# Moving the last part's table accumulation from the Vector engine to a ScalarE staging copy plus GpSimd adds

A Trainium2 kernel in raw Bass, reviewed for correctness before it was run.

## The reference

~~~python
import numpy as np
import jax
import jax.numpy as jnp
def _softmax(x, axis=-1):
    return jax.nn.softmax(x, axis=axis)
def _gelu(x):
    return jax.nn.gelu(x, approximate=True)
def _silu(x):
    return jax.nn.silu(x)
def _sigmoid(x):
    return jax.nn.sigmoid(x)
def _layernorm(x, axis=-1, eps=1e-05):
    m = jnp.mean(x, axis=axis, keepdims=True)
    v = jnp.var(x, axis=axis, keepdims=True)
    return (x - m) / jnp.sqrt(v + eps)
def _scatter_add(tgt, idx, src, axis=0):
    return tgt.at[idx].add(src)
def _segment_sum(src, seg, n):
    return jax.ops.segment_sum(src, seg, n)
kernel_name = 'mk_gnn_ffn_d1_gnn_r8_a1a64c'
def setup_inputs(seed: int=0):
    np.random.seed(seed)
    _w = jnp.asarray
    def _rec_inputs():
        import jax
        import jax.numpy as jnp
        _gk = jax.random.key(seed)
        x = -0.0003713 + 1 * jax.random.normal(jax.random.fold_in(_gk, 1), (12500, 256), jnp.float32)
        _s = jax.random.randint(jax.random.fold_in(_gk, 2), (100000,), 0, 12500, jnp.int32)
        _d = jax.random.randint(jax.random.fold_in(_gk, 3), (100000,), 0, 12500, jnp.int32)
        _loop = jnp.arange(12500, dtype=jnp.int32)
        src = jnp.concatenate([_s, _d, _loop])
        dst = jnp.concatenate([_d, _s, _loop])
        _o = jnp.argsort(dst, stable=True)
        src = src[_o]
        dst = dst[_o]
        edge_attr_32 = 0.000189758 + 1.00013 * jax.random.normal(jax.random.fold_in(_gk, 11), (212500, 32), jnp.float32)
        return (x, src, dst, edge_attr_32)
    x, src, dst, edge_attr_32 = _rec_inputs()
    def _L0_gnn_setup():
        import jax, jax.numpy as jnp
        import numpy as np
        N_NODES = 6250
        N_EDGES = 200000
        IN_CH = 256
        ADAPTER = 64
        EDGE_DIM = 32
        key = jax.random.key(seed)
        ks = jax.random.split(key, 12)
        s = lambda k, shape: jax.random.normal(k, shape, dtype=jnp.float32) * 0.05
        x = jax.random.normal(ks[0], (N_NODES, IN_CH), dtype=jnp.float32)
        edge_index = jax.random.randint(ks[1], (2, N_EDGES), 0, N_NODES, dtype=jnp.int64)
        edge_attr = jax.random.normal(ks[2], (N_EDGES, EDGE_DIM), dtype=jnp.float32)
        return {'x': x, 'edge_index': edge_index, 'edge_attr': edge_attr, 'W_down': s(ks[3], (ADAPTER, IN_CH)), 'b_down': jnp.zeros((ADAPTER,), jnp.float32), 'W_time': s(ks[4], (ADAPTER, EDGE_DIM)), 'b_time': jnp.zeros((ADAPTER,), jnp.float32), 'W_fusion': s(ks[5], (ADAPTER, 2 * ADAPTER)), 'b_fusion': jnp.zeros((ADAPTER,), jnp.float32), 'W_up': s(ks[6], (IN_CH, ADAPTER)), 'b_up': jnp.zeros((IN_CH,), jnp.float32)}
    _L0_gnn_all = _L0_gnn_setup()
    _L0_gnn_in = {k: v for k, v in _L0_gnn_all.items() if k in ('W_down', 'b_down', 'W_time', 'b_time', 'W_fusion', 'b_fusion', 'W_up', 'b_up')}
    del _L0_gnn_all
    def _L0_ffn_setup():
        import jax, jax.numpy as jnp
        import numpy as np
        B, A = (512, 8)
        IN, OUT = (256, 256)
        SH1, SH2 = (256, 128)
        EH1, EH2 = (128, 64)
        E, TOPK = (4, 2)
        def _shared_mlp(x, W1, b1, W2, b2, W3, b3):
            h = jax.nn.relu(x @ W1 + b1)
            h = jax.nn.relu(h @ W2 + b2)
            return h @ W3 + b3
        def _experts_mlp(x, eW1, eb1, eW2, eb2, eW3, eb3):
            h = jax.nn.relu(jnp.einsum('baf,efh->ebah', x, eW1) + eb1[:, None, None, :])
            h = jax.nn.relu(jnp.einsum('ebah,ehg->ebag', h, eW2) + eb2[:, None, None, :])
            o = jnp.einsum('ebag,ego->ebao', h, eW3) + eb3[:, None, None, :]
            return jnp.moveaxis(o, 0, -1)
        key = jax.random.key(seed)
        ks = jax.random.split(key, 16)
        s = 0.05
        return {'x': jax.random.normal(ks[0], (B, A, IN), jnp.float32), 'sW1': jax.random.normal(ks[1], (IN, SH1), jnp.float32) * s, 'sb1': jnp.zeros((SH1,), jnp.float32), 'sW2': jax.random.normal(ks[2], (SH1, SH2), jnp.float32) * s, 'sb2': jnp.zeros((SH2,), jnp.float32), 'sW3': jax.random.normal(ks[3], (SH2, OUT), jnp.float32) * s, 'sb3': jnp.zeros((OUT,), jnp.float32), 'eW1': jax.random.normal(ks[4], (E, IN, EH1), jnp.float32) * s, 'eb1': jnp.zeros((E, EH1), jnp.float32), 'eW2': jax.random.normal(ks[5], (E, EH1, EH2), jnp.float32) * s, 'eb2': jnp.zeros((E, EH2), jnp.float32), 'eW3': jax.random.normal(ks[6], (E, EH2, OUT), jnp.float32) * s, 'eb3': jnp.zeros((E, OUT), jnp.float32), 'gW': jax.random.normal(ks[7], (IN, E), jnp.float32) * s, 'gb': jnp.zeros((E,), jnp.float32)}
    _L0_ffn_all = _L0_ffn_setup()
    _L0_ffn_in = {k: v for k, v in _L0_ffn_all.items() if k in ('sW1', 'sb1', 'sW2', 'sb2', 'sW3', 'sb3', 'eW1', 'eb1', 'eW2', 'eb2', 'eW3', 'eb3', 'gW', 'gb')}
    del _L0_ffn_all
    return {'x': x, 'src': src, 'dst': dst, 'edge_attr_32': edge_attr_32, 'L0_gnn_W_down': _L0_gnn_in['W_down'], 'L0_gnn_b_down': _L0_gnn_in['b_down'], 'L0_gnn_W_time': _L0_gnn_in['W_time'], 'L0_gnn_b_time': _L0_gnn_in['b_time'], 'L0_gnn_W_fusion': _L0_gnn_in['W_fusion'], 'L0_gnn_b_fusion': _L0_gnn_in['b_fusion'], 'L0_gnn_W_up': _L0_gnn_in['W_up'], 'L0_gnn_b_up': _L0_gnn_in['b_up'], 'L0_ffn_sW1': _L0_ffn_in['sW1'], 'L0_ffn_sb1': _L0_ffn_in['sb1'], 'L0_ffn_sW2': _L0_ffn_in['sW2'], 'L0_ffn_sb2': _L0_ffn_in['sb2'], 'L0_ffn_sW3': _L0_ffn_in['sW3'], 'L0_ffn_sb3': _L0_ffn_in['sb3'], 'L0_ffn_eW1': _L0_ffn_in['eW1'], 'L0_ffn_eb1': _L0_ffn_in['eb1'], 'L0_ffn_eW2': _L0_ffn_in['eW2'], 'L0_ffn_eb2': _L0_ffn_in['eb2'], 'L0_ffn_eW3': _L0_ffn_in['eW3'], 'L0_ffn_eb3': _L0_ffn_in['eb3'], 'L0_ffn_gW': _L0_ffn_in['gW'], 'L0_ffn_gb': _L0_ffn_in['gb']}
def reference(x, src, dst, edge_attr_32, L0_gnn_W_down, L0_gnn_b_down, L0_gnn_W_time, L0_gnn_b_time, L0_gnn_W_fusion, L0_gnn_b_fusion, L0_gnn_W_up, L0_gnn_b_up, L0_ffn_sW1, L0_ffn_sb1, L0_ffn_sW2, L0_ffn_sb2, L0_ffn_sW3, L0_ffn_sb3, L0_ffn_eW1, L0_ffn_eb1, L0_ffn_eW2, L0_ffn_eb2, L0_ffn_eW3, L0_ffn_eb3, L0_ffn_gW, L0_ffn_gb):
    import jax
    import jax.numpy as jnp
    def _L0_gnn_ref(x, edge_index, edge_attr, W_down, b_down, W_time, b_time, W_fusion, b_fusion, W_up, b_up):
        import jax, jax.numpy as jnp
        import numpy as np
        N_NODES = 6250
        N_EDGES = 200000
        IN_CH = 256
        ADAPTER = 64
        EDGE_DIM = 32
        n = x.shape[0]
        node_feat = jax.nn.relu(x @ W_down.T + b_down)
        time_feat = jax.nn.relu(edge_attr @ W_time.T + b_time)
        src = edge_index[0]
        sums = jax.ops.segment_sum(time_feat, src, num_segments=n)
        counts = jax.ops.segment_sum(jnp.ones((time_feat.shape[0],), jnp.float32), src, num_segments=n)
        node_time_feat = sums / jnp.maximum(counts, 1.0)[:, None]
        combined = jnp.concatenate([node_feat, node_time_feat], axis=-1)
        fused = jax.nn.relu(combined @ W_fusion.T + b_fusion)
        out = fused @ W_up.T + b_up
        return x + out
    def _L0_ffn_ref(x, sW1, sb1, sW2, sb2, sW3, sb3, eW1, eb1, eW2, eb2, eW3, eb3, gW, gb):
        import jax, jax.numpy as jnp
        import numpy as np
        B, A = (512, 8)
        IN, OUT = (256, 256)
        SH1, SH2 = (256, 128)
        EH1, EH2 = (128, 64)
        E, TOPK = (4, 2)
        def _shared_mlp(x, W1, b1, W2, b2, W3, b3):
            h = jax.nn.relu(x @ W1 + b1)
            h = jax.nn.relu(h @ W2 + b2)
            return h @ W3 + b3
        def _experts_mlp(x, eW1, eb1, eW2, eb2, eW3, eb3):
            h = jax.nn.relu(jnp.einsum('baf,efh->ebah', x, eW1) + eb1[:, None, None, :])
            h = jax.nn.relu(jnp.einsum('ebah,ehg->ebag', h, eW2) + eb2[:, None, None, :])
            o = jnp.einsum('ebag,ego->ebao', h, eW3) + eb3[:, None, None, :]
            return jnp.moveaxis(o, 0, -1)
        all_out = _experts_mlp(x, eW1, eb1, eW2, eb2, eW3, eb3)
        shared = _shared_mlp(x, sW1, sb1, sW2, sb2, sW3, sb3)
        gates = jax.nn.softmax(x @ gW + gb, axis=-1)
        topv, topi = jax.lax.top_k(gates, TOPK)
        topw = jax.nn.softmax(topv, axis=-1)
        sel = jnp.take_along_axis(all_out, topi[:, :, None, :], axis=-1)
        gated = jnp.sum(sel * topw[:, :, None, :], axis=-1)
        return shared + gated
    edge_index = jnp.stack([src, dst])
    x = x + _L0_gnn_ref(_layernorm(x, axis=-1), edge_index, edge_attr_32, L0_gnn_W_down, L0_gnn_b_down, L0_gnn_W_time, L0_gnn_b_time, L0_gnn_W_fusion, L0_gnn_b_fusion, L0_gnn_W_up, L0_gnn_b_up)
    x = x + _L0_ffn_ref(_layernorm(x, axis=-1)[None], L0_ffn_sW1, L0_ffn_sb1, L0_ffn_sW2, L0_ffn_sb2, L0_ffn_sW3, L0_ffn_sb3, L0_ffn_eW1, L0_ffn_eb1, L0_ffn_eW2, L0_ffn_eb2, L0_ffn_eW3, L0_ffn_eb3, L0_ffn_gW, L0_ffn_gb)[0]
    return x
_drawn_inputs = setup_inputs
def setup_inputs(seed=0):
    import zlib
    import numpy as np
    out = dict(_drawn_inputs(seed))
    spreads = {'L0_gnn_b_down': (0.0, 2.0),
     'L0_gnn_b_time': (0.0, 2.0),
     'L0_gnn_b_fusion': (0.0, 0.46),
     'L0_gnn_b_up': (0.0, 0.1),
     'L0_ffn_sb1': (0.0, 0.789),
     'L0_ffn_sb2': (0.0, 0.377),
     'L0_ffn_sb3': (0.0, 0.1),
     'L0_ffn_eb1': (0.0, 2.0),
     'L0_ffn_eb2': (0.0, 0.8),
     'L0_ffn_eb3': (0.0, 0.1),
     'L0_ffn_gb': (0.0, 0.708)}
    factors = {'edge_attr_32': 8.0, 'L0_gnn_W_time': 8.0}
    for name, (base, spread) in spreads.items():
        noise = np.random.default_rng([zlib.crc32(name.encode()), seed]).standard_normal(out[name].shape)
        drawn = base * np.exp(spread * noise) if base else spread * noise
        out[name] = jnp.asarray(drawn.astype(out[name].dtype))
    for name, factor in factors.items():
        out[name] = (out[name] * factor).astype(out[name].dtype)
    return out
~~~

## The kernel before

This version passed the check below.

Parts that the change does not touch are left out, as marked.

~~~python
from contextlib import ExitStack
import concourse.bass as bass
import numpy as np
from concourse import mybir
P = 128
TILES_A_GROUP = 2
GROUPS_A_STEP = 4
GROUPS_A_SET = 104
SETS = 8
BLOCK = 3
NODES_A_BUCKET = 256
SETS_OF_SORT = (1, 1, 2, 2, 2)
def weight_columns(d, a, ed, sh1, sh2, e, h1, h2, out):
    k = d // P
    return {
        "wd": (P, (k, a)), "wt": (3 * ed + 1, (3 * a,)), "wf_node": (2 * a, (2 * a,)), "wf_time": (2 * a, (2 * a,)), "wu": (2 * a, (d,)), "b_u": (P, (d,)),
        "w1": (P, (k, sh1)), "we1": (P, (e, k, h1)), "w2": (P, (k, sh2)), "w3": (P, (out,)), "we2": (P, (e, h2)),
        "we3": (P, (e // 2, out)), "b3": (9 * (e + 1), (out,)), "b3_part": (9 * (e + 1), (3,)), "spread": (9 * (e + 1), (e // 2, P)), "wg": (P, (k, e)), "bg": (P, (e,)),
        "b_d": (2 * a, (1,)), "b_f": (2 * a, (1,)), "b_1": (P, (k,)), "b_2": (P, (1,)), "b_e1": (P, (e,)), "b_e2": (P, (e // 2,)),
    }
def gnn_ffn(nc, x, src_e, src_g, attr, weights, dims, out):
    f32r, f16, u16 = mybir.dt.float32r, mybir.dt.float16, mybir.dt.uint16
    f32, bf16, i32 = mybir.dt.float32, mybir.dt.bfloat16, mybir.dt.int32
    ALU, ACT, AX = mybir.AluOpType, mybir.ActivationFunctionType, mybir.AxisListType
    N, D = x.shape
    D, A, ED, SH1, SH2, E_, H1, H2, OUT = dims
    NT = -(-N // P)
    ET = src_e.shape[1]
    GT, GS, GP = TILES_A_GROUP, GROUPS_A_STEP, GROUPS_A_SET
    G = GT * P
    NGR = ET // GT
    TS = GT * GS
    NS = ET // TS
    SPS = GP // GS
    assert NGR == SETS * GP and NS == SETS * SPS
    HB = NODES_A_BUCKET // P
    NB = -(-NT // HB)
    SH = NODES_A_BUCKET.bit_length() - 1
    RG = (G + NB * (BLOCK - 1)) // BLOCK
    assert RG <= P and NB + 2 <= P
    SETS_OF_PART = (2, 2, 2, 2)
    NPARTS, NSORTS = len(SETS_OF_PART), len(SETS_OF_SORT)
# ... lines 43 to 47 left out
    CH, CL, CR = 128, 3, 1
    CSH = CH.bit_length() - 1
# ... lines 50 to 53 left out
    ONE, MID, LOW, LO, PW = A, A + 2, 2 * A + 2, 3 * A + 2, 3 * A + 4
    ROW = BLOCK * PW
    SW = A + 1
    BW = HB * SW
    Z = 16
    ENDS = CH // Z
    NSMALL = Z.bit_length() - 1
    NZ = NSMALL + ENDS
    N_ZERO_WRITES = NSMALL + ENDS // 2
    ZERO_ROWS = 64
    assert NB + CL - 1 <= ZERO_ROWS and ENDS % 2 == 0 and 2 * ZERO_ROWS == P
    ONES_AT = 3 * ED
    TN = 4
    NG = -(-NT // TN)
    K = D // P
    assert (A, D, H1, H2, E_, SH1, SH2, OUT) == (64, 256, 128, 64, 4, 256, 128, 256)
    EPS = 1e-5
    BIG = float(1 << 17)
    nt = [min(TN, NT - TN * g) for g in range(NG)]
    rows = [[min(P, N - (TN * g + t) * P) for t in range(nt[g])] for g in range(NG)]
    tables = [nc.dram_tensor(f"table{k}", (n * CH, ROW), bf16, kind="Internal").ap() for k, n in enumerate(n_ch)]
    fused_dram = nc.dram_tensor("fused_node", (NG * P, TN * P // 2), f32, kind="Internal").ap()
    x_ln = nc.dram_tensor("x_ln", (NG * P, TN * D), f32, kind="Internal").ap()
    with ExitStack() as ctx:
        def sb(name, shape, dt):
            return ctx.enter_context(nc.sbuf_tensor(name, shape, dt))
        def sem(name):
            return ctx.enter_context(nc.semaphore(name))
        NATTR, NPAY, NROWS, NDEST, NTB, NSLOT, NXA, NIB = 3, 3, 9, 4, 4, 3, 3, 4
        s_w, s_src, s_src_g, s_src_rest, s_zero_ends, s_ends_up = sem("s_w"), sem("s_src"), sem("s_src_g"), sem("s_src_rest"), sem("s_zero_ends"), sem("s_ends_up")
        s_attr = [sem(f"s_attr{i}") for i in range(NATTR)]
        s_scatter = [sem(f"s_scatter{i}") for i in range(NROWS)]
        s_fused_out = [sem(f"s_fused_out{i}") for i in range(2)]
        s_fused_in = [sem(f"s_fused_in{i}") for i in range(2)]
        s_table = [sem(f"s_table{i}") for i in range(NTB)]
        s_x = [sem(f"s_x_in{i}") for i in range(NXA)]
        s_xln = [sem(f"s_xln{i}") for i in range(2)]
        s_xln_in = [sem(f"s_xln_in{i}") for i in range(2)]
        s_out = [sem(f"s_out{i}") for i in range(2)]
        s_iota, s_zeros, s_const, s_narrow, s_attr_one, s_units = sem("s_iota"), sem("s_zeros"), sem("s_const"), sem("s_narrow"), sem("s_attr_one"), sem("s_units")
        s_hi, s_lo_all, s_keys, s_one = sem("s_hi"), sem("s_lo_all"), sem("s_keys"), sem("s_one")
        s_in_bucket, s_bucket_ps, s_size, s_size_ps = sem("s_in_bucket"), sem("s_bucket_ps"), sem("s_size"), sem("s_size_ps")
        s_sort, s_code_ps, s_codes = sem("s_sort"), sem("s_code_ps"), sem("s_codes")
        s_z, s_high, s_less_high, s_mid, s_less_mid, s_low, s_lo = (sem(f"s_{n}") for n in ("z", "high", "less_high", "mid", "less_mid", "low", "lo"))
        s_slot, s_begun, s_dest_ps, s_dest, s_moved, s_rows = (sem(f"s_{n}") for n in ("slot", "begun", "dest_ps", "dest", "moved", "rows"))
        s_b3, s_w1 = sem("s_b3"), sem("s_w1")
        s_hot, s_sum_ps, s_added = sem("s_hot"), sem("s_sum_ps"), sem("s_added")
        s_stat_a, s_mv_a, s_sd_a, s_rs_a = sem("s_stat_a"), sem("s_mv_a"), sem("s_sd_a"), sem("s_rs_a")
        s_xn_a, s_xs_a, s_xt_ps, s_xt_a = sem("s_xn_a"), sem("s_xs_a"), sem("s_xt_ps"), sem("s_xt_a")
        s_down, s_nf_a, s_fuse_a, s_fused_a = sem("s_down"), sem("s_nf_a"), sem("s_fuse_a"), sem("s_fused_a")
        s_minus_half, s_w5_zero, s_w5_one, s_xs_up, s_w5_rows = sem("s_minus_half"), sem("s_w5_zero"), sem("s_w5_one"), sem("s_xs_up"), sem("s_w5_rows")
        s_mean, s_ntf_ps, s_ntf_t, s_fuse_ps = sem("s_mean"), sem("s_ntf_ps"), sem("s_ntf_t"), sem("s_fuse_ps")
        s_pre, s_fused, s_up, s_x1 = sem("s_pre"), sem("s_fused"), sem("s_up"), sem("s_x1")
        s_stat, s_mv, s_var_eps, s_rs, s_xn = sem("s_stat"), sem("s_mv"), sem("s_var_eps"), sem("s_rs"), sem("s_xn")
        s_y_ps, s_yt, s_yt_top, s_yt_high, s_yt_low = sem("s_y_ps"), sem("s_yt"), sem("s_yt_top"), sem("s_yt_high"), sem("s_yt_low")
        s_gate_ps, s_logits, s_gm, s_ge, s_top = sem("s_gate_ps"), sem("s_logits"), sem("s_gm"), sem("s_ge"), sem("s_top")
        s_exp_gap, s_weigh, s_w5, s_w5_ps, s_w5_t = sem("s_exp_gap"), sem("s_weigh"), sem("s_w5"), sem("s_w5_ps"), sem("s_w5_t")
        s_hid_ps, s_hid, s_spread, s_mul = sem("s_hid_ps"), sem("s_hid"), sem("s_spread"), sem("s_mul")
        s_out_ps, s_o = sem("s_out_ps"), sem("s_o")
        w_all = sb("w_all", list(weights.shape), f32)
        views, at, starts = {}, 0, {}
        for name, (used, shape) in weight_columns(*dims).items():
            free = int(np.prod(shape))
            v = w_all[0:used, at:at + free]
            starts[name] = at
            at += free
            if len(shape) > 1:
                names = "abc"[:len(shape)]
# ... lines 122 to 134 left out
        HIGH_BITS = -(1 << 12)
        we3 = views["we3"]
        b3, b3_part = views["b3"], views["b3_part"]
        S = 9 * (E_ + 1)
# ... lines 139 to 156 left out
        SUMS = (NB + 1) * BW
# ... lines 158 to 162 left out
        ARENA = 31840
# ... lines 164 to 183 left out
        NGM, NCM = max(ng), max(n_ch)
        FIRST = parts[0][1] * TS
# ... lines 186 to 207 left out
        SM = max(SETS_OF_SORT)
# ... lines 209 to 214 left out
        TC = CL * CR * BLOCK
# ... lines 216 to 296 left out
        moved = ctx.enter_context(nc.psum_tensor("moved", [P, 4 * 512], f32))
        bank = [moved[:, 512 * i:512 * (i + 1)] for i in range(4)] + [ctx.enter_context(nc.psum_tensor(f"bank{i}", [P, 512], f32)) for i in range(4, 8)]
# ... lines 299 to 310 left out
        SIZE = {name: i + 1 for i, name in enumerate((
            "cnt", "halved", "n_blocks", "blocks_to", "rows_i", "chunks_i", "rows_f", "chunks", "first", "row0", "begin", "place", "placed", "started", "hop_f", "hop0", "hop1",
            "raised", "units_i", "odd", "units_f", "units", "unplaced", "zero_idx_small", "end", "zero_f", "zero_v", "zero_idx", "offs", "total", "half", "half_f", "load_rows"))}
        SIZE_PS = {name: i + 1 for i, name in enumerate(("begin", "hop", "offs"))}
        def size_no(k, name):
            return k * len(SIZE) + SIZE[name]
        def size_ps_no(k, name):
            return k * len(SIZE_PS) + SIZE_PS[name]
        STAGES = []
# ... lines 320 to 322 left out
        NST = len(STAGES)
        MIDDLE = ("split", "runs", "blocks", "places")
        SORT_STEPS = 2 * NST + len(MIDDLE) + 1
# ... lines 326 to 332 left out
        sort_windows = [None, (1, 20), (24, 46), (55, 98), (107, 150)]
        assert all(w is None or w[1] % 2 == 0 and w[1] + 2 * SETS_OF_SORT[b] < sort_cuts[b] * SPS for b, w in enumerate(sort_windows))
        sort_at, code_at = {}, {}
        for b in range(1, NSORTS):
# ... lines 337 to 345 left out
        NODE_STEPS = {"load": 0, "stats": 1, "root": 2, "inverse": 3, "normed": 4, "keep_x": 5, "transposes": 5, "evacuate": 5, "down": 6, "down_relu": 6, "fuse": 7, "keep": 7, "store": 8}
        PAIRED = ("down", "down_relu", "fuse", "keep", "store")
        assert NT % 2 == 0 and TN % 2 == 0 and 2 * A == P
        for a in range(NT):
            for name, k in NODE_STEPS.items():
                if name in PAIRED and a % 2 == 0:
                    continue
                node_at.setdefault(1 + 2 * a + k, []).append((a, name))
        bucket_at, sizes_at, ends_at = {}, {}, {}
        SIZE_CUTS = (0, 8, 13, 25, 29)
        size_steps = SIZE_CUTS[-1]
        at = 2
        for k in range(1, NPARTS):
            for b in range(NB):
                bucket_at.setdefault(at + b // 5, []).append((k, b))
            at += -(-NB // 5) + 1
            for i in range(len(SIZE_CUTS) - 1):
                sizes_at[at] = (k, i)
                at += 1
        assert at < parts[0][1]
        for k in range(NPARTS):
            first, last = parts[k][0] + 4, parts[k][1] - 2
            for r in range(N_ZERO_WRITES):
                ends_at.setdefault(first + r * (last - first) // N_ZERO_WRITES, []).append((k, r))
        ends_up_at = {parts[k][0] + 2: k for k in range(NPARTS)}
        b3_at = 4
        w1_pieces_at = {24 + 3 * c: c for c in range(W1_PIECES)}
        sum_first = [sum(loads[:k]) for k in range(NPARTS)]
        N_LOADS = sum(loads)
        LAST = NPARTS - 1
        turn_at = {}
        for k in range(LAST):
            start, stop = parts[k + 1][0] + 4, parts[k + 1][1] + 1
            n_turns = loads[k] + 2
            for i in range(n_turns):
                turn_at.setdefault(start + i * (stop - start) // n_turns, []).append((k, i - 1))
        last_turns = [(LAST, n) for n in range(-1, loads[LAST] + 1)]
        n_steps = max(NS + 2, max(node_at) + 1)
        ZB, SB, MB = 4, (5, 6), 7
        moved8 = moved[:].rearrange("p (s c) -> p s c", c=256)
        z = bank[ZB][:, :].rearrange("p (t a) -> p t a", a=A)
        dest_ps = bank[MB][:, 400:400 + GS]
        def part_of_pay(s, c0, n):
            return pay[s % NPAY][:, :, c0:c0 + n]
        def upper(s, c0, n):
            return pay[s % NPAY].bitcast(bf16)[:, :, 2 * c0 + 1:2 * (c0 + n):2]
        def scattered(n):
            return 16 * (n // NROWS + 1)
        def sum_bank(t, c):
            return bank[SB[t % 2]][:, c * BW:(c + 1) * BW]
        def bucket_tiles(k):
            return hi[:, parts[k][0] * TS:parts[k][1] * TS]
        BX, BO, BH, BS, BG = (0, 1), (2, 3), (4, 5), 6, 7
        U = {name: i for i, name in enumerate(("h1_0", "h1_1", "e1_0", "e1_1", "h2", "e1_2", "e2_0", "e1_3", "e2_1"))}
        TOP, WEIGH = 15, 9
# ... lines 401 to 410 left out
        def turn_loads(k, n):
            if n == -1:
                return range(min(NTB - 1, loads[k]))
            return range(n + NTB - 1, min(n + NTB, loads[k]))
        def sync_program(e):
            e.dma_start(src_i, src_e).then_inc(s_src, 16)
            e.dma_start(w_all[:], weights).then_inc(s_w, 16)
            def load_attr(n):
                if n >= NATTR:
                    e.wait_ge(s_z, n - NATTR + 1)
                e.dma_start(attr_in[n % NATTR][0:ONES_AT], attr[:, n, :, :]).then_inc(s_attr[n % NATTR], 16)
            row_reg = e.alloc_register("row")
            def load_table(k, n):
                t = sum_first[k] + n
                if n == 0:
                    e.wait_ge(s_size, size_no(k, "load_rows"))
                if t >= NTB:
                    e.wait_ge(s_sum_ps, CL * (t - NTB + 1))
                if n == 0:
                    for g in range(parts[k][1] * GS - NROWS, parts[k][1] * GS):
# ... lines 431 to 433 left out
                row = e.snap(row_reg, min_val=0, max_val=(loads[k] - 1) * CL * CH)
                e.dma_start(tab[t % NTB], tables[k][bass.ds(row, CL * CH), :].rearrange("(c p r) w -> p c r w", p=P, r=CR)).then_inc(s_table[t % NTB], 16)
            for n in range(NATTR):
                load_attr(n)
            for step in range(n_steps):
# ... lines 439 to 443 left out
                if step in ends_up_at:
                    k = ends_up_at[step]
                    e.wait_ge(s_size, size_no(k, "zero_idx"))
                    e.dma_start(zero_idx[k][ZERO_ROWS:2 * ZERO_ROWS, NSMALL:N_ZERO_WRITES], zero_idx[k][0:ZERO_ROWS, N_ZERO_WRITES:NZ]).then_inc(s_ends_up, 16)
                for a, name in node_at.get(step, []):
# ... lines 449 to 474 left out
            def landed_x1(g):
                return 2 * (g + 1)
            e.wait_ge(s_added, N_LOADS * CL)
            for a in range(NT - 2, NT):
                e.wait_ge(s_xln[a % 2], 16 * (a // 2 + 1))
# ... lines 480 to 495 left out
        def tensor_program(e):
            def count_bucket(k, b):
                i = k * NB + b
                e.wait_ge(s_in_bucket, i + 1)
                if b == 0 and k:
                    e.wait_ge(s_size, size_no(k - 1, "load_rows"))
                for j in range(GT):
                    mm = e.matmul(bank[SB[0]][:, 0:ng[k]], pick_bucket[:, P - 1 - b:2 * P - 1 - b], in_bucket[i % NIB][:, 0:ng[k], j], start=b == 0 and j == 0, stop=b == NB - 1 and j == GT - 1)
                mm.then_inc(s_bucket_ps, 1)
            def sizes(k, phase):
                ps = bank[SB[0]]
                if phase == 0:
                    e.wait_ge(s_size, size_no(k, "chunks"))
                    e.matmul(ps[:, 500:501], below[:], col_f[:, 1:2], start=True, stop=True)
                    e.matmul(ps[:, 0:ng[k]], below[:], n_blocks[:, 0:ng[k]], start=True, stop=True).then_inc(s_size_ps, 1)
                if phase == 1:
                    e.wait_ge(s_size, size_no(k, "placed"))
                    e.matmul(ps[:, 0:ng[k]], step_back[:], place[:, 0:ng[k]], start=True, stop=True).then_inc(s_size_ps, 1)
                if phase == 2:
                    e.wait_ge(s_size, size_no(k, "hop_f"))
                    e.wait_ge(s_size, size_no(k, "started"))
                    e.matmul(ps[0:1, 500:501], end_col[:], col_f[:, 2:3], start=True, stop=True)
                    e.matmul(ps[0:1, 0:n_ch[k]], ones_bf[0:NB + 1, 0:1], started[0:NB + 1, 0:n_ch[k]], start=True, stop=True).then_inc(s_size_ps, 1)
            def turn_codes(b, q):
                e.wait_ge(s_sort, sort_no(b + 1))
# ... lines 521 to 533 left out
            def move(s, a):
                n = GS * s + a
                if a == 0:
                    e.wait_ge(s_low, s + 1)
# ... lines 538 to 541 left out
                for h in range(BLOCK):
                    for j in range(GT):
                        t = GT * a + j
                        mm = e.matmul(moved8[:, 4 * (n % 2) + h, 0:PW], slot_hot[s % NSLOT][:, t, h * P:(h + 1) * P], upper(s, 0, PW)[:, t, :], start=j == 0, stop=j == GT - 1)
                mm.then_inc(s_moved, 1)
            def take_off(s, c0):
                return e.matmul(z, minus_ident[:], upper(s, c0, A), start=False, stop=True, skip_group_check=True)
            def find_rows(s):
                k = part_of[s]
                if s == parts[k][0]:
                    e.wait_ge(s_size, size_no(k, "hop1"))
                e.wait_ge(s_begun, s + 1)
                for a in range(GS):
                    for h in range(2):
                        mm = e.matmul(dest_ps[:, a:a + 1], begun[s % NSLOT][:, a, :], hop[k][:, GS * (s - parts[k][0]) + a, h:h + 1], start=h == 0, stop=h == 1)
                mm.then_inc(s_dest_ps, 1)
            def add_up(k, n, c):
                t = sum_first[k] + n
                e.wait_ge(s_hot, CL * t + c + 1)
                if t >= 2:
                    e.wait_ge(s_added, CL * (t - 1))
                else:
                    e.wait_ge(s_size, size_no(LAST, "load_rows"))
                ps = sum_bank(t, c)
                for v in range(HB):
                    for i in range(CR * BLOCK):
                        one_hot = hot[t % 2][:, c * CR * BLOCK + i, v * P:(v + 1) * P]
                        r, c0 = i // BLOCK, i % BLOCK * PW
                        for at, w in ((0, SW), (MID, A), (LOW, A)):
                            mm = e.matmul(ps[:, v * SW:v * SW + w], one_hot, tab[t % NTB][:, c, r, c0 + at:c0 + at + w], start=i == 0 and at == 0, stop=i == CR * BLOCK - 1 and at == LOW, skip_group_check=True)
                mm.then_inc(s_sum_ps, 1)
            e.wait_ge(s_const, 1)
            for b in range(NB):
                count_bucket(0, b)
            for phase in range(3):
# ... lines 577 to 581 left out
            for step in range(n_steps):
                s = step
                moving = 0 <= s - 1 < NS
                chunks = [(k, n, c) for k, n in turn_at.get(step, []) if 0 <= n < loads[k] for c in range(CL)]
                if moving:
                    move(s - 1, 0)
                if s < NS:
                    e.wait_ge(s_high, s + 1)
                    take_off(s, 0).then_inc(s_less_high, 1)
# ... lines 591 to 593 left out
                for k, n, c in chunks[:third]:
                    add_up(k, n, c)
                if s < NS:
                    e.wait_ge(s_mid, s + 1)
                    take_off(s, MID).then_inc(s_less_mid, 1)
                if moving:
                    move(s - 1, 2)
                if 0 < s < NS:
                    e.wait_ge(s_dest, s)
                    for a, done in node_at.get(step - 1, []):
# ... lines 604 to 741 left out
        def vector_program(e):
            def size_step(k, i):
                ps, n, m = bank[SB[0]], ng[k], n_ch[k]
                def sized(ins):
                    return ins.then_inc(s_size, 1)
                def after(name):
                    e.wait_ge(s_size, size_no(k, name))
                if i == 0:
                    e.wait_ge(s_bucket_ps, (k + 1) * NB)
                    sized(e.tensor_scalar(cnt_i[:, 0:n], ps[:, 0:n], float(BLOCK - 1), 171.0, ALU.add, ALU.mult))
                elif i == 1:
# ... lines 753 to 828 left out
                elif i == 25:
                    e.wait_ge(s_size_ps, size_ps_no(k, "offs"))
                    sized(e.tensor_scalar(offs[0:1, offs_at[k]:offs_at[k] + m], ps[0:1, 0:m], -1.0, float(BW), ALU.add, ALU.mult))
                    sized(e.tensor_scalar(tot_i[:], ps[0:1, 500:501], float(CL - 1), 171.0, ALU.add, ALU.mult))
# ... lines 833 to 851 left out
            def after_op():
                e.wait_ge(s_sort, sorted_ops[0])
            def exchange(stage, old, new, n):
                d, flip = STAGES[stage]
                o5 = old.rearrange("p (m t d) s -> p m t d s", t=2, d=d)
# ... lines 857 to 868 left out
            def sort_step(b, i):
# ... lines 870 to 920 left out
                else:
                    after_op()
                    op(e.tensor_tensor(v(t[0]), v(f[NST % 2]), b3d(idx_key, G, n), ALU.subtract))
                    assert sorted_ops[0] == sort_no(b + 1)
            regs = [e.alloc_register(f"column{i}") for i in range(CL)]
            PIECE = CR * BLOCK
            def begin_hot(k, n):
                t = sum_first[k] + n
                if t == 0:
                    e.wait_ge(s_const, 3)
                e.wait_ge(s_table[t % NTB], 16 * (t // NTB + 1))
                if t >= 2:
                    e.wait_ge(s_sum_ps, CL * (t - 1))
            def hot_piece(k, n, c):
                t = sum_first[k] + n
                lo_of = tab[t % NTB].rearrange("p c r (h w) -> p (c r h) w", h=BLOCK)[:, c * PIECE:(c + 1) * PIECE, LO:LO + 2]
                e.tensor_tensor(in_pairs(hot[t % 2][:, c * PIECE:(c + 1) * PIECE]), pairs(iota_lo, PIECE), each_pair(lo_of, NODES_A_BUCKET), ALU.is_equal).then_inc(s_hot, 1)
            def fetch_column(t, c):
                e.reg_load(regs[c], offs[0:1, t * CL + c:t * CL + c + 1])
            def begin_add(k, n):
                t = sum_first[k] + n
                if t == 0:
                    e.wait_ge(s_size, size_no(LAST, "load_rows"))
                    e.wait_ge(s_zeros, 2)
                    for c in range(CL):
                        fetch_column(t, c)
                e.wait_ge(s_sum_ps, CL * (t + 1))
            def add_chunk(k, n, c):
                t = sum_first[k] + n
                if CL * t + c:
                    e.wait_ge(s_added, CL * t + c)
                column = e.snap(regs[c], min_val=0, max_val=NB * BW)
                d = sums[:, bass.ds(column, BW)]
                e.tensor_tensor(d, d, sum_bank(t, c), ALU.add).then_inc(s_added, 1)
            def turn(k, n):
                adding, making = n >= 1, n + 1 < loads[k]
                if adding:
                    begin_add(k, n - 1)
                for c in range(CL):
                    if adding:
                        add_chunk(k, n - 1, c)
                    if making:
                        if c == 0:
                            begin_hot(k, n + 1)
                        hot_piece(k, n + 1, c)
                    if adding and sum_first[k] + n < N_LOADS:
                        fetch_column(sum_first[k] + n, c)
            e.wait_ge(s_iota, 1)
            e.tensor_scalar(below[:], iota_row[:], iota_col[:, 0:1], None, ALU.is_gt)
            e.tensor_scalar(ident[:], iota_row[:], iota_col[:, 0:1], None, ALU.is_equal).then_inc(s_narrow, 1)
            e.tensor_scalar(step_back[:], iota_row[:], -1.0, iota_col[:, 0:1], ALU.add, ALU.is_equal).then_inc(s_narrow, 1)
            e.memset(ones_bf[:], 1.0)
            e.memset(eps_col[:], EPS)
            e.memset(zeros_row, 0.0)
            e.memset(pick_bucket[:], 0.0).then_inc(s_narrow, 1)
            e.tensor_scalar(real_col[:], iota_col[:], float(NB), None, ALU.is_lt)
            e.tensor_scalar(end_col[:], iota_col[:], float(NB), None, ALU.is_equal)
            e.tensor_scalar(zeroed_col[:], iota_col[:], float(NB + CL - 1), None, ALU.is_lt)
            e.tensor_scalar(big_col[:], iota_col[:], float(NB), BIG, ALU.is_equal, ALU.mult)
            e.tensor_scalar(idx_key, idx_f, 1024.0, 1.0, ALU.mult, ALU.add)
            e.tensor_copy(idx_i, idx_f).then_inc(s_narrow, 1)
# ... lines 982 to 1004 left out
            for i in range(SORT_STEPS):
                sort_step(0, i)
                if i < NB:
                    count_bucket(0, i)
                if 1 <= i - NB <= size_steps:
                    size_step(0, i - NB - 1)
            for i in range(SORT_STEPS - NB - 1, size_steps):
                size_step(0, i)
            def one_hots(s):
                k = part_of[s]
                if s == parts[k][0]:
                    e.wait_ge(s_size, size_no(k, "begin"))
                if s >= NSLOT:
                    e.wait_ge(s_dest_ps, s - NSLOT + 1)
                begin4 = begin[k][:, GS * (s - parts[k][0]):GS * (s - parts[k][0] + 1), :]
                e.tensor_tensor(in_pairs(begun[s % NSLOT]), pairs(iota_16[:, 0:P], GS), each_pair(begin4, P), ALU.is_ge).then_inc(s_begun, 1)
                if s % SPS == 0:
                    e.wait_ge(s_codes, s // SPS + 1)
                if s == 0:
                    e.wait_ge(s_const, 2)
                if s >= NSLOT:
                    e.wait_ge(s_moved, GS * (s - NSLOT + 1))
                code8 = codes.rearrange("p g j u -> p (g j) u")[:, s * TS:(s + 1) * TS, :]
                e.tensor_tensor(in_pairs(slot_hot[s % NSLOT]), pairs(iota_16, TS), each_pair(code8, BLOCK * P), ALU.is_equal).then_inc(s_slot, 1)
            one_hots(0)
            for step in range(n_steps):
# ... lines 1031 to 1036 left out
                if step == 0:
# ... lines 1038 to 1041 left out
                    for b in range(1, NSORTS):
                        n, at = SETS_OF_SORT[b], sort_cuts[b] * G
                        e.tensor_tensor(keys[b], srcg_i[:, at:at + G * n].rearrange("p (g s) -> p g s", s=n), b3d(idx_i, G, n), ALU.add).then_inc(s_keys, 1)
                    e.wait_ge(s_hi, 4)
                    e.tensor_copy(hi[:, FIRST:], src_j[:, FIRST:]).then_inc(s_hi, 1)
# ... lines 1047 to 1106 left out
            def mean(g):
# ... lines 1108 to 1119 left out
                e.tensor_tensor(side, s3[:, :, 0:A].rearrange("p (h q) a -> p h q a", q=2), of_tile, ALU.mult).then_inc(s_mean, 1)
            e.wait_ge(s_added, N_LOADS * CL)
            e.memset(minus_half, -0.5).then_inc(s_minus_half, 1)
            e.tensor_scalar(w5_t, iota_row[:, 0:1].to_broadcast([P, TN * P]), 0.0, None, ALU.mult).then_inc(s_w5_rows, 1)
# ... lines 1124 to 1276 left out
        def scalar_program(e):
            def relu_z(s, c0):
                return e.activation(part_of_pay(s, c0, A), z, ACT.Relu)
            def keep_rows(n):
                e.wait_ge(s_moved, n + 1)
                if n >= NROWS:
                    e.wait_ge(s_scatter[n % NROWS], scattered(n - NROWS))
                e.activation(row_buf[n % NROWS], moved8[:, 4 * (n % 2):4 * (n % 2) + 3, 0:PW], ACT.Copy).then_inc(s_rows, 1)
            def keep_codes(b, q):
                q += sort_cuts[b]
# ... lines 1287 to 1296 left out
            def relu_high(s):
                e.wait_ge(s_z, s + 1)
                if s >= NPAY:
                    e.wait_ge(s_moved, GS * (s - NPAY + 1))
                relu_z(s, 0).then_inc(s_high, 1)
                e.activation(pay[s % NPAY][:, :, LO:LO + 2], b3d(lo[:, s * TS:(s + 1) * TS], TS, 2), ACT.Copy).then_inc(s_lo, 1)
            e.dma_start(srcg_i[:, 0:G], src_g[:, 0:G]).then_inc(s_src_g, 16)
            e.dma_start(srcg_i[:, G:], src_g[:, G:]).then_inc(s_src_rest, 16)
            e.wait_ge(s_iota, 1)
            e.activation(held[:], iota_col[:, 0:1].to_broadcast(list(held.shape)), ACT.Copy, scale=0.0).then_inc(s_zeros, 1)
            e.activation(sums[:], iota_col[:, 0:1].to_broadcast(list(sums.shape)), ACT.Copy, scale=0.0).then_inc(s_zeros, 1)
            e.wait_ge(s_hi, 3)
            e.activation(lo[:, 0:FIRST], src_i[:, 0:FIRST], ACT.Copy).then_inc(s_lo_all, 1)
            e.wait_ge(s_w, 16)
            e.wait_ge(s_lo_all, 1)
            e.wait_ge(s_one, NPAY)
            relu_high(0)
            for step in range(n_steps):
# ... lines 1315 to 1326 left out
                if moving:
                    keep_rows(GS * (s - 1) + 2)
                if s < NS:
                    keep_dest(s)
                for a, name in node_at.get(step, []):
# ... lines 1332 to 1344 left out
                    if name == "evacuate":
                        e.wait_ge(s_xt_ps, a + 1)
                        if a >= 2:
                            e.wait_ge(s_down, a // 2)
                        e.activation(xt_a[a % 2].rearrange("p k m -> p (k m)"), bank[MB][:, 0:K * P], ACT.Copy).then_inc(s_xt_a, 1)
                    if name == "down_relu":
                        e.wait_ge(s_down, a // 2 + 1)
# ... lines 1352 to 1358 left out
                            e.wait_ge(s_fused_out[j % 2], 32 * (j // 2))
                        e.activation(fused_a[j % 2], bank[MB][:, 256:384], ACT.Identity, bias=b_f).then_inc(s_fused_a, 1)
                if step in code_at:
                    keep_codes(*code_at[step])
                if step == 1:
                    e.wait_ge(s_hi, 6)
                    e.activation(lo[:, FIRST:], src_i[:, FIRST:], ACT.Copy).then_inc(s_lo_all, 1)
                if s + 1 < NS:
                    relu_high(s + 1)
                if moving:
                    keep_rows(GS * (s - 1) + 3)
            def relu(g, name, out_sb, bias):
                u = hid_no(g, name)
                e.wait_ge(s_hid_ps, u)
                e.activation(out_sb[:, 0:nt[g] * P], bank[BH[(u - 1) % 2]][:, 0:nt[g] * P], ACT.Relu, bias=bias).then_inc(s_hid, 1)
            e.wait_ge(s_added, N_LOADS * CL)
            for i in range(NG + 1):
                h, g = i - 1, i
                heavy, light = i > 0, i < NG
                if heavy:
                    relu(h, "h1_0", h1[:, 0, :], b_1[:, 0:1])
                    relu(h, "h1_1", h1[:, 1, :], b_1[:, 1:2])
                if light:
                    e.wait_ge(s_ntf_ps, g + 1)
                    if g:
                        e.wait_ge(s_fuse_ps, g)
                    e.activation(ntf_t, bank[BS][:, 0:2 * P], ACT.Copy).then_inc(s_ntf_t, 1)
                if heavy:
                    relu(h, "e1_0", e1[:, 0, :], b_e1[:, 0:1])
                if light:
                    e.wait_ge(s_pre, g + 1)
# ... lines 1390 to 1393 left out
                if heavy:
# ... lines 1395 to 1405 left out
                    if h == 0:
                        e.wait_ge(s_w5_rows, 1)
                    e.activation(w5_t[0:S, 0:n * P], bank[BG][0:S, 0:n * P], ACT.Copy).then_inc(s_w5_t, 1)
                    if h:
                        e.wait_ge(s_mul, 2 * h)
                    relu(h, "e2_0", e2r[:, 0, :], b_e2[:, 0:1])
                    relu(h, "e1_3", e1[:, 3, :], b_e1[:, 3:4])
                if light:
# ... lines 1414 to 1418 left out
                    for k in range(K):
                        e.activation(yt[:, k, 0:w], bank[BX[k]][:, 0:w], ACT.Copy).then_inc(s_yt, 1)
                if heavy:
                    relu(h, "e2_1", e2r[:, 1, :], b_e2[:, 1:2])
                if light:
                    if g:
                        e.wait_ge(s_hid_ps, hid_no(g - 1, "e1_3"))
                    for k in range(K):
                        e.wait_ge(s_yt_top, K * g + k + 1)
                        e.activation(yt_halves[0][:, k, 0:w], yt_top[:, k, 0:w], ACT.Copy).then_inc(s_yt_high, 1)
                    n = nt[g]
                    e.wait_ge(s_gm, 2 * g + 2)
                    e.activation(ge[:, 0:n, :], lg[:, 0:n, :], ACT.Exp).then_inc(s_ge, 1)
        def gpsimd_program(e):
# ... lines 1433 to 1441 left out
            ins.then_inc(s_units, 1)
            for i, q in enumerate(pay):
                if i:
                    e.wait_ge(s_one, i)
                e.memset(q[:, :, ONE:ONE + 1], 1.0)
                e.memset(q[:, :, ONE + 1:ONE + 2], 0.0).then_inc(s_one, 1)
            def zero_ends(k, r):
# ... lines 1449 to 1451 left out
                if r == 0:
                    if k == 0:
                        e.wait_ge(s_zeros, 1)
                    e.wait_ge(s_size, size_no(k, "zero_idx"))
                if r == NSMALL:
                    e.wait_ge(s_ends_up, 16 * (k + 1))
                e.indirect_dma_start(out=zrows, out_offset=bass.IndirectOffsetOnAxis(ap=zero_idx[k][rows_of, r:r + 1], axis=0),
                                     in_=zsrc[rows_of, 0:unit * ROW], in_offset=None, bounds_check=n_ch[k] * CH // unit - 1, oob_is_err=False).then_inc(s_zero_ends, 16)
            for step in range(n_steps):
                if 0 <= step - 1 < NS:
                    s = step - 1
                    k = part_of[s]
                    e.wait_ge(s_dest, s + 1)
                    for a in range(GS):
                        n = GS * s + a
                        e.wait_ge(s_rows, n + 1)
                        e.indirect_dma_start(out=tables[k], out_offset=bass.IndirectOffsetOnAxis(ap=dest[s % NDEST][:, a:a + 1], axis=0),
                                             in_=row_buf[n % NROWS].rearrange("p h w -> p (h w)"), in_offset=None, bounds_check=n_ch[k] * CH - 1, oob_is_err=False).then_inc(s_scatter[n % NROWS], 16)
                for k, r in ends_at.get(step, []):
                    zero_ends(k, r)
            def add_up_bias(g):
                e.wait_ge(s_xln_in[g % 2], 16 * (g // 2 + 1))
                xs_g = xs[g % 2][:, 0:nt[g], :]
                e.tensor_tensor(xs_g, xs_g, b3r(b_u, nt[g], D), ALU.add).then_inc(s_xs_up, 1)
            e.wait_ge(s_minus_half, 1)
            add_up_bias(0)
            for g in range(NG):
                n = nt[g]
                e.wait_ge(s_var_eps, g + 1)
                if g:
                    e.wait_ge(s_xn, g)
                e.tensor_tensor(rs[:, 0:n], var_eps[:, 0:n], minus_half[:, 0:n], ALU.pow).then_inc(s_rs, 1)
                if g + 1 < NG:
                    e.wait_ge(s_xn, g + 1)
                    add_up_bias(g + 1)
        with nc.Block() as block:
# ... lines 1488 to 1502 left out
def kernel(**inputs):
# ... lines 1504 to 1510 left out
    total = SETS * GROUPS_A_SET * group
    assert n < node_tiles * P and edges <= total
    src = np.full((total,), node_tiles * P - 1, np.int32)
    src[:edges] = a["src"]
# ... lines 1515 to 1539 left out
    parts = {
        "wd": by_partition(a[g + "W_down"].T), "wt": wt,
        "wf_node": wf_node.reshape(2 * down, 2 * down), "wf_time": wf_time.reshape(2 * down, 2 * down),
        "wu": np.tile(a[g + "W_up"].T, (2, 1)), "b_u": np.broadcast_to(a[g + "b_up"], (P, d)),
        "w1": by_partition(a[f + "sW1"]), "w2": by_partition(a[f + "sW2"]), "w3": a[f + "sW3"],
        "we1": ew1.reshape(e, -1, P, h1).transpose(2, 0, 1, 3), "we2": ew2.transpose(1, 0, 2),
        "we3": ew3.reshape(e // 2, 2 * h2, -1).transpose(1, 0, 2), "b3": np.tile(np.vstack([a[f + "eb3"], a[f + "sb3"][None]]), (9, 1)), "b3_part": b3_part, "spread": spread,
        "wg": by_partition(a[f + "gW"]), "bg": np.broadcast_to(a[f + "gb"], (P, e)),
        "b_d": np.tile(a[g + "b_down"], 2)[:, None], "b_f": np.tile(a[g + "b_fusion"], 2)[:, None],
# ... lines 1549 to 1565 left out
    for name, v in given:
        v = np.ascontiguousarray(v)
        arrays[f"in_{name}"] = v
        args.append(nc.dram_tensor(f"in_{name}", v.shape, mybir.dt.from_np(v.dtype), kind="ExternalInput").ap())
    args.append(nc.dram_tensor("out_rows", (n, d), mybir.dt.float32, kind="ExternalOutput").ap())
# ... lines 1571 to 1573 left out
~~~

## The change

After the step loop, the last part's table loads are summed in a serial tail in which the Vector engine both builds one-hots and adds PSUM sums into `sums`. The change leaves Vector with only the one-hots. ScalarE, idle by then, copies each chunk's sum from PSUM into a ring of six slots laid over the spent `pay` buffers. GpSimd, which cannot read PSUM, adds each slot into `sums` at the run-time column. A new semaphore `s_staged` hands slots to GpSimd and returns PSUM banks to TensorE, while `s_added` keeps counting over both adders.

~~~diff
--- before.py
+++ after.py
@@ -96,9 +96,9 @@
         s_sort, s_code_ps, s_codes = sem("s_sort"), sem("s_code_ps"), sem("s_codes")
         s_z, s_high, s_less_high, s_mid, s_less_mid, s_low, s_lo = (sem(f"s_{n}") for n in ("z", "high", "less_high", "mid", "less_mid", "low", "lo"))
         s_slot, s_begun, s_dest_ps, s_dest, s_moved, s_rows = (sem(f"s_{n}") for n in ("slot", "begun", "dest_ps", "dest", "moved", "rows"))
         s_b3, s_w1 = sem("s_b3"), sem("s_w1")
-        s_hot, s_sum_ps, s_added = sem("s_hot"), sem("s_sum_ps"), sem("s_added")
+        s_hot, s_sum_ps, s_added, s_staged = sem("s_hot"), sem("s_sum_ps"), sem("s_added"), sem("s_staged")
         s_stat_a, s_mv_a, s_sd_a, s_rs_a = sem("s_stat_a"), sem("s_mv_a"), sem("s_sd_a"), sem("s_rs_a")
         s_xn_a, s_xs_a, s_xt_ps, s_xt_a = sem("s_xn_a"), sem("s_xs_a"), sem("s_xt_ps"), sem("s_xt_a")
         s_down, s_nf_a, s_fuse_a, s_fused_a = sem("s_down"), sem("s_nf_a"), sem("s_fuse_a"), sem("s_fused_a")
         s_minus_half, s_w5_zero, s_w5_one, s_xs_up, s_w5_rows = sem("s_minus_half"), sem("s_w5_zero"), sem("s_w5_one"), sem("s_xs_up"), sem("s_w5_rows")
@@ -372,8 +372,11 @@
         w1_pieces_at = {24 + 3 * c: c for c in range(W1_PIECES)}
         sum_first = [sum(loads[:k]) for k in range(NPARTS)]
         N_LOADS = sum(loads)
         LAST = NPARTS - 1
+        TAIL = sum_first[LAST]
+        NSTAGE = 2 * CL
+        stage = [pay[i // CL].rearrange("p t w -> p (t w)")[:, i % CL * BW:(i % CL + 1) * BW] for i in range(NSTAGE)]
         turn_at = {}
         for k in range(LAST):
             start, stop = parts[k + 1][0] + 4, parts[k + 1][1] + 1
             n_turns = loads[k] + 2
@@ -557,9 +560,11 @@
                 mm.then_inc(s_dest_ps, 1)
             def add_up(k, n, c):
                 t = sum_first[k] + n
                 e.wait_ge(s_hot, CL * t + c + 1)
-                if t >= 2:
+                if t >= TAIL + 2:
+                    e.wait_ge(s_staged, CL * (t - 1 - TAIL))
+                elif t >= 2:
                     e.wait_ge(s_added, CL * (t - 1))
                 else:
                     e.wait_ge(s_size, size_no(LAST, "load_rows"))
                 ps = sum_bank(t, c)
@@ -952,9 +957,9 @@
                 column = e.snap(regs[c], min_val=0, max_val=NB * BW)
                 d = sums[:, bass.ds(column, BW)]
                 e.tensor_tensor(d, d, sum_bank(t, c), ALU.add).then_inc(s_added, 1)
             def turn(k, n):
-                adding, making = n >= 1, n + 1 < loads[k]
+                adding, making = n >= 1 and k < LAST, n + 1 < loads[k]
                 if adding:
                     begin_add(k, n - 1)
                 for c in range(CL):
                     if adding:
@@ -962,9 +967,9 @@
                     if making:
                         if c == 0:
                             begin_hot(k, n + 1)
                         hot_piece(k, n + 1, c)
-                    if adding and sum_first[k] + n < N_LOADS:
+                    if adding and sum_first[k] + n < TAIL:
                         fetch_column(sum_first[k] + n, c)
             e.wait_ge(s_iota, 1)
             e.tensor_scalar(below[:], iota_row[:], iota_col[:, 0:1], None, ALU.is_gt)
             e.tensor_scalar(ident[:], iota_row[:], iota_col[:, 0:1], None, ALU.is_equal).then_inc(s_narrow, 1)
@@ -1370,8 +1375,15 @@
             def relu(g, name, out_sb, bias):
                 u = hid_no(g, name)
                 e.wait_ge(s_hid_ps, u)
                 e.activation(out_sb[:, 0:nt[g] * P], bank[BH[(u - 1) % 2]][:, 0:nt[g] * P], ACT.Relu, bias=bias).then_inc(s_hid, 1)
+            e.wait_ge(s_moved, GS * NS)
+            for j in range(CL * loads[LAST]):
+                t, c = TAIL + j // CL, j % CL
+                e.wait_ge(s_sum_ps, CL * t + c + 1)
+                if j >= NSTAGE:
+                    e.wait_ge(s_added, CL * TAIL + j - NSTAGE + 1)
+                e.activation(stage[j % NSTAGE], sum_bank(t, c), ACT.Copy).then_inc(s_staged, 1)
             e.wait_ge(s_added, N_LOADS * CL)
             for i in range(NG + 1):
                 h, g = i - 1, i
                 heavy, light = i > 0, i < NG
@@ -1468,8 +1480,18 @@
                         e.indirect_dma_start(out=tables[k], out_offset=bass.IndirectOffsetOnAxis(ap=dest[s % NDEST][:, a:a + 1], axis=0),
                                              in_=row_buf[n % NROWS].rearrange("p h w -> p (h w)"), in_offset=None, bounds_check=n_ch[k] * CH - 1, oob_is_err=False).then_inc(s_scatter[n % NROWS], 16)
                 for k, r in ends_at.get(step, []):
                     zero_ends(k, r)
+            columns = [e.alloc_register(f"tail_column{i}") for i in range(CL)]
+            e.wait_ge(s_size, size_no(LAST, "load_rows"))
+            for j in range(CL * loads[LAST]):
+                at = CL * TAIL + j
+                e.reg_load(columns[j % CL], offs[0:1, at:at + 1])
+                e.wait_ge(s_staged, j + 1)
+                e.wait_ge(s_added, at)
+                column = e.snap(columns[j % CL], min_val=0, max_val=NB * BW)
+                d = sums[:, bass.ds(column, BW)]
+                e.tensor_tensor(d, d, stage[j % NSTAGE], ALU.add).then_inc(s_added, 1)
             def add_up_bias(g):
                 e.wait_ge(s_xln_in[g % 2], 16 * (g // 2 + 1))
                 xs_g = xs[g % 2][:, 0:nt[g], :]
                 e.tensor_tensor(xs_g, xs_g, b3r(b_u, nt[g], D), ALU.add).then_inc(s_xs_up, 1)
~~~

## The check

The check is the build for the chip, then a run in the instruction-level simulator with its race detector on. The run must end, and the outputs must be finite and agree with the reference within bounds. The ways it can end:

A. it passes
B. a data race: two accesses to the same memory (SBUF, PSUM or DRAM) that nothing orders, a PSUM bank conflict among them
C. a semaphore race: a wait that different increments can meet, or an increment or clear that is not ordered with a wait and can change what the wait sees
D. deadlock or hang: instructions wait on each other for ever, whether the build finds the cycle, the simulator stops, or the run times out
E. NaN or inf turns up in an output or on the way
F. wrong values: finite, but they differ from the reference by more than the check allows
G. a read of memory that was never written or still holds another tile's data, or an access out of bounds
H. the build refuses the kernel: no space, an operand or instruction that the hardware rules do not allow, or a check of the builder such as low-precision accumulation
I. the chip stops the program with an error

## The review, before the run

**PSUM banks 5 and 6 (least trust).** `sum_bank(t, c)` is `bank[SB[t % 2]][:, c * BW:(c + 1) * BW]`. With `BW` = 2·65 = 130 and `CL` = 3, all three chunks of a load lie in one 2 KiB bank, at columns 0–129, 130–259 and 260–389, on all 128 partitions.

TensorE writes the chunks one after another. `add_up(k, n, c)` waits on `s_hot` and, for `t >= TAIL + 2`, on `s_staged >= CL * (t - 1 - TAIL)`. That wait covers load t−2 only; nothing orders chunk c+1 after the copy of chunk c of the same load.

The old reader took the whole load first: `begin_add` has `e.wait_ge(s_sum_ps, CL * (t + 1))`. The new ScalarE loop waits only for `CL * t + c + 1`, then reads the bank with `e.activation(stage[j % NSTAGE], sum_bank(t, c), ACT.Copy)`.

Take t = TAIL, c = 0. ScalarE is released at count 3·TAIL+1 and reads columns 0–129. At that moment TensorE is free to issue the 18 matmuls of chunk 1 into columns 130–259 of the same bank. Chunk 1 against chunk 2 is the same, so each load has two such pairs.

Vector may build one-hots a load ahead (`s_sum_ps >= CL * (t - 1)`), so `s_hot` need not hold TensorE back. The copy takes roughly 250 ns, so real overlap is likely.

The bytes are disjoint, but the Trainium skill's PSUM page says that two engines in one bank and quadrant collide whatever the columns, and that the guard must be by bank. The code shown otherwise keeps to this: `moved8` alternates between bank pairs, and the old tail waited for full loads on both sides.

**Reuse of the banks between loads.** For t = TAIL and TAIL+1, TensorE waits for `s_added >= CL * (t - 1)`, at most 3·TAIL, which Vector supplies. From TAIL+2 on, `s_staged` covers all three chunks of load t−2. Safe.

**Stage slots.** `pay` holds 8·196 = 1568 words per partition if its shape follows the slices. Three slots need 390, and six slots use `pay[0]` and `pay[1]`. `e.wait_ge(s_moved, GS * NS)` puts staging after the last matmul that reads `pay`. Slot reuse waits for `CL * TAIL + j - NSTAGE + 1`, which is exactly the add of copy j−6. GpSimd waits for `s_staged >= j + 1`. Safe.

**`sums` and `s_added`.** Vector now makes 3·TAIL increments, since `adding` needs `k < LAST` and all turns of earlier parts lie in `turn_at`. GpSimd's first add waits for 3·TAIL and each later add for its predecessor. The total is still `N_LOADS * CL`, which the later phase waits for. Two engines increment the semaphore, but in separate, ordered ranges.

**Columns.** Vector stops fetching at TAIL, and GpSimd fetches from `offs` at `CL * TAIL + j` after `load_rows` of LAST. The index is the same as before. `snap` follows each `reg_load`, with the same bounds.

**Deadlock.** TensorE waits on ScalarE for load t−2, ScalarE on GpSimd for copy j−6, and GpSimd on copy j. GpSimd enters the tail only after issuing every scatter, so the table loads can proceed. There is no cycle.

**Later aliases of `pay`.** The visible next-phase work on sync, Vector and ScalarE waits for the full `s_added`. GpSimd follows `s_minus_half`, which Vector raises after that wait. Safe as far as shown.

**Build and numerics.** GpSimd touches only SBUF. An fp32 Copy followed by an fp32 add in the same order should leave values unchanged. All 130 columns of a slot are written before they are read. One more semaphore fits.

The doubt that remains is whether the detector judges PSUM by bank or by byte.

A 15%, B 75%, C 3%, D 2%, E 0.5%, F 1.5%, G 1%, H 1.5%, I 0.5%.

Forecast: B.

## The result

The version failed with a data race.

~~~text
PsumBankConflict: PSUM bank conflict (core 0): Activation READ(bank5) and the earlier PE WRITE(bank5) both use PSUM bank 5, partitions 0-31, and nothing orders them: the earlier instruction is PE instruction #21565 and engine Activation is only synchronized with PE instructions through #21543. Two engines may not access one 2048-byte PSUM bank within the same 32-partition quadrant at the same time, reads included and whether or not their bytes overlap (here partitions 0-127 on PE and 0-127 on Activation): the bank is one single-ported RAM per partition and the hardware does not arbitrate. On trn2 the NEFF runs to completion and NRT reports TRAINIUM_NC_ERROR_TYPE_PSUM_COLLISION (NRT_EXEC_COMPLETED_WITH_ERR, code 1004), a colliding read can return corrupted data and a colliding Activation or DVE write is mostly dropped; measured for every pairing of a PE write, an Activation read or write and a DVE read or write in one block, clean across quadrants and across banks. Order the two with a semaphore wait, or put them on different banks. (neuron-cc's scheduler fences such pairs, in a pass concourse does not run; Tile serializes the accesses to each PSUM bank.)
Prior Instruction I-30333 :  PE Matmult out=[dt.float32@bank5_set+260:[[512, 128], [1, 65]]] in=[dt.bfloat16@arena_set+50460:[[63680, 128], [1, 65]], dt.bfloat16@arena_set+57936:[[63680, 128], [1, 128]]] start_tensor_calc=False stop_tensor_calc=False tile_size=(128, 128) tile_position=(0, 0) 
Current Instruction I-60353 : ACT Activation wait:S[s_sum_ps]>=721 out=[dt.float32@arena_set+11482:[[31840, 128], [1, 130]]] in=[dt.float32@bank5_set:[[512, 128], [1, 130]], 0, 1, 0] func=ActivationFunctionType.Copy  update:S[s_staged]++1
~~~

## The repair

A later version passed the same check. Against the failing version:

~~~diff
--- before.py
+++ after.py
@@ -1373,19 +1373,19 @@
                 if moving:
                     keep_rows(GS * (s - 1) + 3)
             def relu(g, name, out_sb, bias):
                 u = hid_no(g, name)
                 e.wait_ge(s_hid_ps, u)
                 e.activation(out_sb[:, 0:nt[g] * P], bank[BH[(u - 1) % 2]][:, 0:nt[g] * P], ACT.Relu, bias=bias).then_inc(s_hid, 1)
             e.wait_ge(s_moved, GS * NS)
             for j in range(CL * loads[LAST]):
                 t, c = TAIL + j // CL, j % CL
-                e.wait_ge(s_sum_ps, CL * t + c + 1)
+                e.wait_ge(s_sum_ps, CL * (t + 1))
                 if j >= NSTAGE:
                     e.wait_ge(s_added, CL * TAIL + j - NSTAGE + 1)
                 e.activation(stage[j % NSTAGE], sum_bank(t, c), ACT.Copy).then_inc(s_staged, 1)
             e.wait_ge(s_added, N_LOADS * CL)
             for i in range(NG + 1):
                 h, g = i - 1, i
                 heavy, light = i > 0, i < NG
                 if heavy:
                     relu(h, "h1_0", h1[:, 0, :], b_1[:, 0:1])
~~~

## Why

**The fault.** `sum_bank(t, c)` returns `bank[SB[t % 2]][:, c * BW:(c + 1) * BW]`, so the three chunks of one load share one 2 KiB bank on all 128 partitions. The changed ScalarE loop waits no further than its own chunk:

`e.wait_ge(s_sum_ps, CL * t + c + 1)`

It then reads that chunk's 130 columns with `e.activation(stage[j % NSTAGE], sum_bank(t, c), ACT.Copy)`. On the other side, `add_up` holds TensorE back with `e.wait_ge(s_staged, CL * (t - 1 - TAIL))`, or with `s_added` for earlier loads. Both reach no further than load t−2. No line orders the later chunks of load t against the copy of an earlier chunk of load t.

**From the code to the message.** The Activation waits for `S[s_sum_ps]>=721`. With `CL` = 3, CL·t + c + 1 = 721 gives t = 240 and c = 0. Load 240 is even, so its bank is `SB[0]`, bank 5, and the read is `bank5_set:[[512, 128], [1, 130]]`, columns 0–129.

The matmul writes `bank5_set+260` with width 65. Offsets count elements, and 260 = 2·130, so this is chunk 2 of a load, at v = 0. Only the `(0, SW)` slice is 65 wide.

The instruction numbers agree. A chunk has 2·3·3 = 18 matmuls. If #21543 is the last matmul of chunk 0 and the numbering has no separate entry for the waits between, chunk 1 ends at #21561. Chunk 2 then begins at #21562, and #21565 is its fourth matmul: i = 1, 65 wide, with `start` false, as printed.

So TensorE had gone on past chunk 1 into chunk 2, while the Activation's wait vouched for nothing after chunk 0. The bytes are disjoint; the bank is the same.

**The repair.** Its single changed line is `e.wait_ge(s_sum_ps, CL * (t + 1))`. For load 240 the count becomes 723, reached only when chunk 2's last matmul has completed. Every copy of a load now follows every TensorE write of that load.

The other direction was already closed. For every load but the last two, the next write to the same bank belongs to load t+2, whose wait evaluates to `s_staged` ≥ CL·(t + 1 − TAIL), that is, all three copies of load t. With both directions held, the bank passes whole from TensorE to ScalarE and back. After the last two loads the next writer is the next phase, whose TensorE lines are left out.

This cures the fault rather than hiding it: the missing ordering is added and the access pattern is unchanged. It restores the rule of the old Vector reader, `e.wait_ge(s_sum_ps, CL * (t + 1))` in `begin_add`. It adds no cycle, because TensorE needs no copy of load t in order to finish load t. Load t+1 lies in the other bank and can still overlap the copies. The repair has no unrelated lines.

**Not settled.** Whether load 240 is the first of the last part depends on `loads`, whose values are not printed. The message shows that nothing orders the pair; it does not show that the two overlapped in time in that run.

## On a chip

Yes, whenever the copy and a later chunk's matmul overlap in time: the Trainium skill's PSUM page reports that two engines in one bank and quadrant raise `PSUM_COLLISION` (status 1004) even at disjoint columns, and that the colliding reader mostly gets wrong data. Those values would go through `stage` into `sums`. This rests on that page and the tool message; the kernel was not run on a chip in what is shown.

## The review in hindsight

The forecast was right, and so was the cause. The deciding step set the new per-chunk wait beside the `s_staged` wait, which covers nothing after load t−2, and beside the whole-load wait of `begin_add`, while counting all three chunks into one bank.

One statement was wrong: "Chunk 1 against chunk 2 is the same, so each load has two such pairs." It counted each copy against the next chunk alone. Nothing makes TensorE wait for a copy after chunk 1 either, so there are three unordered pairs: copy 0 with chunk 1, copy 0 with chunk 2, and copy 1 with chunk 2. The tool reported the one left out, copy 0 with chunk 2. The `add_up` waits already showed this, since none of them waits for a copy of the current load; the `s_hot` wait counts Vector's one-hots.

"Real overlap is likely" was a guess about timing. The message rests on missing order and does not confirm the guess. The closing doubt, bank or byte, is answered by the message: by bank within a 32-partition quadrant.

## What to carry to other kernels

When a PSUM reader moves to another engine or to a finer grain, list every tile in its bank and check that the wait covers the producer's last write to the bank before the hand-over, not just to the tile being read. Then check the opposite direction: the producer's next write to that bank must wait for the last read. A per-piece hand-off in which the producer does not wait for the reader between pieces needs the pieces in different banks or different 32-partition quadrants; disjoint columns do not help.
